# A change to a kernel

A Trainium2 kernel in raw Bass. Each change is traced through the code before it is run; then its result is given, and at the end why.

## The inputs

From the reference program:

~~~python
kernel_name = 'mk_conv_seq_d2_conv_nchw192_r2_9e36c9'
~~~

The reference program's inputs, by name, type and shape:

~~~text
x: float32 [8, 96, 64, 64]
L0_conv_plk_filter: float32 [96, 1, 17, 17]
L0_conv_bn1_gamma: float32 [96]
L0_conv_bn1_beta: float32 [96]
L0_conv_bn1_mean: float32 [96]
L0_conv_bn1_var: float32 [96]
L0_conv_pw_weight: float32 [96, 96]
L0_conv_bn2_gamma: float32 [96]
L0_conv_bn2_beta: float32 [96]
L0_conv_bn2_mean: float32 [96]
L0_conv_bn2_var: float32 [96]
L0_conv_se_w1: float32 [32, 96]
L0_conv_se_b1: float32 [32]
L0_conv_se_w2: float32 [96, 32]
L0_conv_se_b2: float32 [96]
L0_conv_gamma: float32 [1]
L1_conv_ln_g: float32 [96]
L1_conv_ln_b: float32 [96]
L1_conv_W_in: float32 [96, 384]
L1_conv_conv_w: float32 [192, 4]
L1_conv_conv_b: float32 [192]
L1_conv_W_xproj: float32 [192, 38]
L1_conv_W_dt: float32 [6, 192]
L1_conv_b_dt: float32 [192]
L1_conv_A_log: float32 [192, 16]
L1_conv_D: float32 [192]
L1_conv_W_out: float32 [192, 96]
~~~

## The kernel

This version passes the check below. Parts that the changes do not touch are left out, as marked.

~~~python
from contextlib import ExitStack
from functools import partial
import concourse.bass as bass
from concourse import mybir
F32 = mybir.dt.float32
BF16 = mybir.dt.bfloat16
ALU = mybir.AluOpType
ACT = mybir.ActivationFunctionType
AX_X = mybir.AxisListType.X
P = 128
B, C, H, W = 8, 96, 64, 64
L = H * W
# ... lines 13 to 16 left out
XH = W // 2
SHIFTS = PAD + 1
NEAR = PAD // 2
XP = XH + 2 * NEAR
CB = 4
BATCHES = C // CB
FCOLS = SHIFTS * 2
FROWS = 2 * K
YG = 4
NYG = H // YG
DI = 192
HALF = DI // 2
DS = 16
DR = 6
DCONV = 4
T = 1024
SL = 512
NS = L // SL
CHUNKS = L // T
HALO = DCONV - 1
XN = T + 2 * HALO
GC = P // DS
UNITS = DI // GC
HU = UNITS // 2
QN = 32 // GC
# ... lines 42 to 48 stand in the diff
    if when is True or not isinstance(when, (bool, int)) or when:
        eng.wait_ge(sem, count)
def over_slices(eng, *stages):
    most = max(lead for lead, _ in stages)
    def image(b, last=False):
        for s in range(NS):
            for lead, what in stages:
                if s + lead < NS:
                    what(b, s + lead)
                elif not last:
                    what(b + 1, s + lead - NS)
    for s in range(most):
        for lead, what in stages:
            if s >= most - lead:
                what(0, s - (most - lead))
    image(0)
    with eng.Fori(1, B - 1) as b:
        image(b)
    image(B - 1, last=True)
def after(eng, sem, count):
    if not isinstance(count, int) or count > 0:
        eng.wait_ge(sem, count)
def load_exp_ln(nc):
    nc.scalar.add_instruction(mybir.InstLoadActFuncSet(name=nc.get_next_instruction_name(), act_func_set_id=EXP_LN, ins=[], outs=[]))
def convolution(nc, d, hs):
    with ExitStack() as ctx:
        def sb(name, shape, dt=F32):
            return ctx.enter_context(nc.sbuf_tensor(name, shape, dt))
        def sem(name):
            return ctx.enter_context(nc.semaphore(name))
# ... lines 79 to 92 left out
        pw = [ctx.enter_context(nc.psum_tensor(f"pw{i}", [P, SL], F32)) for i in range(2)]
        pc = [ctx.enter_context(nc.psum_tensor(f"pc{i}", [P, SL], F32)) for i in range(CB)]
# ... lines 95 to 109 left out
        after = [range(NYG // CB * i, NYG // CB * (i + 1)) for i in range(CB)]
        with nc.Block() as block:
# ... lines 112 to 140 left out
            def evacuate_weights(eng, copy, s, buf, bank, yg, batches_before):
                if batches_before is not None:
# ... lines 143 to 171 left out
            def _(dve):
# ... lines 173 to 179 left out
                nc.vector.scalar_tensor_tensor(filt_tmp, upper(f), masks[:, 0:1], f, ALU.mult, ALU.add).then_inc(filt_step, 1)
                dve.wait_ge(filt_step, 1)
                nc.vector.scalar_tensor_tensor(f, upper(filt_tmp), masks[:, 1:2], filt_tmp, ALU.mult, ALU.add).then_inc(filt_step, 1)
# ... lines 183 to 185 left out
                nc.vector.tensor_tensor(scale[:, :], bnt[:, 1, :], bnp[:, 0, :], ALU.mult).then_inc(bn_dve, 1)
                dve.wait_ge(bn_dve, 2)
                nc.vector.tensor_tensor(bnt[:, 2, :], scale[:, :], bnp[:, 2, :], ALU.mult).then_inc(bn_dve, 1)
# ... lines 189 to 193 left out
                def batch_norm(s, buf, loads):
                    dve.wait_ge(x_in[buf], 16 * loads)
                    for c in range(CB):
                        at = s * CB + c
                        last = nc.vector.tensor_scalar(xpad[buf][:, c, :, NEAR:NEAR + XH], xraw[buf][:, c, :, :],
                                                       scale[:, bass.ds(at, 1)], shift[:, bass.ds(at, 1)], ALU.mult, ALU.add)
                    last.then_inc(x_ready, 1)
                def next_norm(i, par):
                    wait(dve, conv_done[1 - par], CB * (i + par), True)
# ... lines 203 to 239 left out
def pointwise(nc, d, hs, gate):
    with ExitStack() as ctx:
        def sb(name, shape, dt=F32):
            return ctx.enter_context(nc.sbuf_tensor(name, shape, dt))
        def sem(name):
            return ctx.enter_context(nc.semaphore(name))
# ... lines 246 to 263 left out
        pt = [ctx.enter_context(nc.psum_tensor(f"pt{i}", [P, SL], F32)) for i in range(2)]
        pp = [ctx.enter_context(nc.psum_tensor(f"pp{i}", [P, SL], F32)) for i in range(2)]
        ps = [ctx.enter_context(nc.psum_tensor(f"ps{i}", [P, SL], F32)) for i in range(2)]
# ... lines 267 to 279 left out
        loads = [(ident[:, :], d["ident"]), (wpw[:, :], d["pw_t"]), (se1[:, :], d["se_w1_t"]), (se2[:, :], d["se_w2_t"]),
                 (b1[:, :], d["se_b1"].unsqueeze(1)), (b2[:, :], d["se_b2"].unsqueeze(1)),
                 (gam[:, :], d["gamma"].partition_broadcast(C))]
        loads += [(bn[:, i:i + 1], d["bn2_" + n].unsqueeze(1)) for i, n in enumerate(("gamma", "beta", "mean", "var"))]
        with nc.Block() as block:
            @block.sync
            def _(sp):
                for dst, src in loads:
# ... lines 288 to 294 left out
            def _(pe):
                pe.wait_ge(p_in, 16 * len(loads))
# ... lines 297 to 316 left out
            def _(dve):
# ... lines 318 to 321 left out
                nc.vector.tensor_tensor(bt[:, 2:3], bt[:, 1:2], bn[:, 0:1], ALU.mult).then_inc(bn_v, 1)
                dve.wait_ge(bn_v, 2)
                nc.vector.tensor_tensor(bt[:, 1:2], bt[:, 2:3], bn[:, 2:3], ALU.mult).then_inc(bn_v, 1)
# ... lines 325 to 334 left out
                nc.vector.tensor_scalar(mean[:, :], mean[:, :], 1.0 / L, None, ALU.mult).then_inc(se_mean, 1)
                dve.wait_ge(se_sig, 1)
                nc.vector.tensor_scalar(gate[:, :], sig[:, :], gam[:, 0:1], None, ALU.mult)
            @block.scalar
            def _(act):
                act.wait_ge(p_in, 16 * len(loads))
# ... lines 341 to 355 left out
def normalise(nc, d, gate):
    RING = 8
    NM = 4
    with ExitStack() as ctx:
        def sb(name, shape, dt=F32):
            return ctx.enter_context(nc.sbuf_tensor(name, shape, dt))
        def sem(name):
            return ctx.enter_context(nc.semaphore(name))
# ... lines 364 to 376 left out
        pm = [ctx.enter_context(nc.psum_tensor(f"pm{i}", [P, SL], F32)) for i in range(NM)]
        pv = [ctx.enter_context(nc.psum_tensor(f"pv{i}", [P, SL], F32)) for i in range(NM)]
# ... lines 379 to 381 left out
        stored = [sem(f"ln_stored{i}") for i in range(RING)]
# ... lines 383 to 393 left out
        with nc.Block() as block:
            @block.sync
            def _(sp):
# ... lines 397 to 409 left out
                for r in range(RING):
                    sp.wait_ge(stored[r], 16 * (B * NS // RING))
            @block.vector
            def _(dve):
# ... lines 414 to 416 left out
                def add(b, s):
# ... lines 418 to 420 left out
                    nc.vector.scalar_tensor_tensor(x1[:, r, :], h_in[:, r, :], gate[:, bass.ds(b, 1)], x_in[:, r, :],
                                                   ALU.mult, ALU.add).then_inc(added, 1)
# ... lines 423 to 428 left out
                def gain(b, s):
                    r = s % RING
                    dve.wait_ge(scaled, NS * b + s + 1)
                    after(dve, stored[r], 16 * (NS // RING * b + s // RING))
                    nc.vector.tensor_scalar(xo[:, r, :], xs[:, r, :], lng[:, 0:1], lng[:, 1:2], ALU.mult, ALU.add).then_inc(affine, 1)
# ... lines 434 to 447 left out
            def _(act):
# ... lines 449 to 462 left out
                def store(b, s):
                    act.wait_ge(affine, NS * b + s + 1)
                    act.dma_start(xn[b, :, HALO + s * SL:HALO + (s + 1) * SL], xo[:, s % RING, :]).then_inc(stored[s % RING], 16)
                over_slices(act, (4, square), (3, invert), (0, store))
            @block.gpsimd
            def _(pool):
                def scale(b, s):
# ... lines 470 to 473 left out
                    nc.gpsimd.tensor_tensor(xs[:, r, :], xc[:, r, :], rs[:, r, :], ALU.mult).then_inc(scaled, 1)
# ... lines 475 to 487 left out
def weights(nc, d, w):
    with ExitStack() as ctx:
        def sb(name, shape, dt=F32):
            return ctx.enter_context(nc.sbuf_tensor(name, shape, dt))
        def sem(name):
            return ctx.enter_context(nc.semaphore(name))
# ... lines 494 to 499 left out
        a_log = sb("a_log", [P, QN, UNITS])
# ... lines 501 to 505 left out
        loads = []
        for tap, lo, hi, j, at in tap_rows():
            rows = slice(at, at + hi - lo)
            loads.append((w_in[rows, j, :], d["w_in"][lo:hi, 0:DI]))
            loads.append((taps[rows, j, :], d["conv_taps"][tap * DI:(tap + 1) * DI].partition_broadcast(hi - lo)))
        for col, at, h, lo, hi in channel_rows():
            rows = slice(at, at + hi - lo)
            loads.append((wx[rows, col, :], d["w_x"][lo:hi, h, :]))
            for k, name in enumerate(("conv_b", "dt_b", "skip")):
                loads.append((vectors[rows, k, col, :], d[name][lo:hi, :]))
        loads += [(w["dt"][64 * s:64 * s + DR, :], d["w_dt"]) for s in range(2)]
        loads.append((ident[:, 0:P], d["ident"]))
        loads += [(ident[64 * s:64 * s + 64, P:DI], d["ident"][0:64, 0:64]) for s in range(2)]
        loads += [(states[i * DS:(i + 1) * DS, :], d["ident"][0:DS, 0:DS]) for i in range(3)]
        for k in range(QN):
            rows = slice(32 * k, 32 * k + 32)
            loads.append((w["gather"][rows, :], d["gather"].rearrange("(g s) n -> g s n", s=DS)[:, 0:4, 32 * k:32 * k + 32]))
            for q in range(QN):
                loads.append((a_log[rows, q, :], d["a_log"].rearrange("(g s) n -> g s n", s=DS)[:, 4 * q:4 * q + 4, :]))
        with nc.Block() as block:
            @block.sync
            def _(sp):
                for dst, src in loads[0::2]:
                    sp.dma_start(dst, src).then_inc(w_loaded, 16)
            @block.scalar
            def _(act):
                for dst, src in loads[1::2]:
                    act.dma_start(dst, src).then_inc(w_loaded, 16)
                act.wait_ge(w_loaded, 16 * len(loads))
# ... lines 535 to 539 left out
                nc.scalar.mul(w["a"][:, :], w["a"][:, :], -1.0)
            @block.vector
            def _(dve):
                nc.vector.memset(w["low"][:, :, :], 0.0).then_inc(low_zero, 1)
                dve.wait_ge(w_loaded, 16 * len(loads))
                nc.vector.tensor_tensor(w["conv"][:, :, :], w_in[:, :, :], taps[:, :, :], ALU.mult)
                for q in range(QN):
                    nc.vector.tensor_copy(w["spread"][:, q, :].rearrange("p (c s) -> p c s", s=4),
                                          states[:, 4 * q:4 * q + 4].unsqueeze(1).broadcast_to([3 * DS, 32, 4]))
                dve.wait_ge(low_zero, 1)
                nc.vector.tensor_copy(w["low"][:, :, 0:DR], wx[:, :, 0:DR])
                nc.vector.tensor_copy(w["low"][:, :, 32:64], wx[:, :, DR:])
                for k, to in enumerate((w["conv_b"], w["dt_b"], skip)):
                    for col, at, h, lo, hi in channel_rows():
                        rows = slice(at, at + hi - lo)
                        last = nc.vector.tensor_copy(to[rows, col:col + 1], vectors[rows, k, col, h:h + 1])
                last.then_inc(skip_ready, 1)
                dve.wait_ge(skip_ready, 1)
                nc.vector.tensor_scalar(w["skip"][:, 0:P], ident[:, 0:P], skip[:, 0:1], None, ALU.mult)
                nc.vector.tensor_scalar(w["skip"][:, P:DI], ident[:, P:DI], skip[:, 1:2], None, ALU.mult)
def scan(nc, d, w):
    with ExitStack() as ctx:
        def sb(name, shape, dt=F32):
            return ctx.enter_context(nc.sbuf_tensor(name, shape, dt))
        def sem(name):
# ... lines 565 to 575 stand in the diff
        b_rep = {q: sb(f"b_rep{q}", [P, T]) for q in POOL_QUADS}
        stack_b = pair("stack_b", lambda n: sb(n, [3 * DS, T]))
        decay = [sb(f"decay{i}", [P, T]) for i in range(NDA)]
        drive_p = pair("drive_p", lambda n: sb(n, [P, T]))
        hring = [sb(f"hring{i}", [P, T]) for i in range(NHR)]
        hc = [sb(f"hc{i}", [P, T]) for i in range(NHC)]
        carry = sb("carry", [P, 2, UNITS])
        ends = sb("ends", [P, 3, UNITS])
        xn = sb("xn", [P, 3, T])
        xc = sb("xc", [P, T + SL])
        xa = pair("xa", lambda n: sb(n, [P, T + SL]))
        low = sb("low", [P, SL])
        y_sb = sb("y_sb", [P, SL])
        soft = sb("soft", [P, T + SL])
# ... lines 590 to 596 stand in the diff
        b_spread = sem("b_spread")
        decay_ready = sem("decay_ready")
        drive_ready = sem("drive_ready")
        pool_drive = sem("pool_drive")
        scanned = sem("scanned")
        kept = sem("kept")
        carried = sem("carried")
        c_applied = sem("c_applied")
        summed = sem("summed")
        y_ready = sem("y_ready")
        y_stored = sem("y_stored")
        xn_in = sem("xn_in")
        prep_done = sem("prep_done")
        prep_out = sem("prep_out")
        silu_done = sem("silu_done")
        soft_step = sem("soft_step")
        dt_ready = sem("dt_ready")
        u_ready = sem("u_ready")
        b_split = sem("b_split")
        bc_stored = sem("bc_stored")
        b_raw_in = sem("b_raw_in")
        b_split_stored = sem("b_split_stored")
        stack_in = pair("stack_in")
        c_in = [sem(f"c_in{q}") for q in range(QN)]
        b_in = {q: sem(f"b_in{q}") for q in POOL_QUADS}
        dt_stored = pair("dt_stored")
        u_stored = pair("u_stored")
        dt_in = pair("dt_in")
        u_in = pair("u_in")
# ... lines 626 to 628 left out
        PART = (slice(0, SL), slice(SL, T), slice(T, T + SL))
        HALVES = (slice(0, T), slice(T, T + SL))
        SILU_AT = 0
        LOW_AT = 2
        DT_AT = (4, 5, 6)
        CONV_AT = ((8, 9, 10), (12, 13, 14), (16, 17, 18))
        SUM_AT = (6, 11)
        U_AT = (8, 13)
        BSPLIT_AT = 10
        XN_AT = 2
        BC_AT, B_RAW_AT, B_SPLIT_STORE_AT, STACK_AT = 4, 7, 12, 15
        B_AT = tuple(11 + i for i in range(len(POOL_QUADS)))
        C_AT = (16, 18, 20, 22)
        DT_STORE_AT = (7, 13)
        U_STORE_AT = (9, 15)
        TAP_ROWS = tap_rows()
        NG = UNITS // 8
        Y_STORE_AT = tuple(8 * (g + 1) + 2 if g < NG - 1 else UNITS for g in range(NG))
        NPD = len(BY_POOL)
        NDD = UNITS - NPD
        def by_dve(n):
            return sum(1 for m in range(n) if m not in BY_POOL)
        def by_pool(n):
            return n - by_dve(n)
        def drives(n, pn):
            return NDD * pn + by_dve(n + 1)
        def pool_drives(n, pn):
# ... lines 656 to 661 stand in the diff
        def earlier(lag, u, n, it, dr):
            if isinstance(u, int) and u < lag:
                return None
            if n >= lag:
                return u - lag, n - lag, it, dr
            return u - lag, n - lag + UNITS, it - (1 - dr), 1 - dr
        def later(lead, u, n, it, dr):
            if n + lead < UNITS:
                return u + lead, n + lead, it, dr
            return u + lead, n + lead - UNITS, it + dr, 1 - dr
        def run(eng, *tasks):
            for kind, pn in (("conv", 0), ("prep", 0), ("conv", 1)):
                for m in range(UNITS):
                    for has, what in tasks:
                        if has == kind:
                            what(m, pn, 0, pn)
            for n in range(LEAD):
                for kind, what in tasks:
                    if kind == "front":
                        what(n, n, 0, 0)
            with eng.Fori(0, ITERS) as it:
                for dr in range(2):
                    p = 2 * it + dr
                    for m in range(UNITS):
                        n = m + LEAD
                        where = (n, it, dr) if n < UNITS else (n - UNITS, it + dr, 1 - dr)
                        for kind, what in tasks:
                            if kind == "front":
                                what(UNITS * p + n, *where)
                            elif kind == "back":
                                what(m, p, it, dr)
                            elif kind == "prep":
                                what(m, p + 1, it + dr, 1 - dr)
                            else:
                                what(m, p + 2, it + 1, dr)
                    for kind, what in tasks:
                        if kind == "back":
                            what(UNITS, p, it, dr)
        with nc.Block() as block:
            @block.sync
            def _(sp):
                def ready(*counts):
                    return [c if isinstance(c, int) else sp.snap(sp.to_reg(c)) for c in counts]
# ... lines 705 to 708 left out
                def load_dt(u, n, it, dr):
                    pn = 2 * it + dr
                    stored, free = ready(16 * 4 * (pn + 1), u - 8)
                    if n == 0:
                        sp.wait_ge(dt_stored[0], stored)
                    if n == 16:
                        sp.wait_ge(dt_stored[1], stored)
                    wait(sp, decay_ready, free, not isinstance(u, int) or u >= 16)
                    r, _ = place(n, dr)
                    sp.dma_start(dt_rep[r][:, :, :].rearrange("p b t -> p (b t)"), rows_by_four(d["dt_scr"][dr], n // 8)).then_inc(dt_in[r], 16)
                def load_u(u, n, it, dr):
                    pn = 2 * it + dr
                    was = earlier(9, u, n, it, dr)
                    first = isinstance(u, int) and u < 16
                    counts = (0, 0) if first else (drives(was[1], 2 * was[2] + was[3]), pool_drives(was[1], 2 * was[2] + was[3]))
                    stored, dve_free, pool_free = ready(16 * 4 * (pn + 1), *counts)
                    if n == 0:
                        sp.wait_ge(u_stored[0], stored)
                    if n == 16:
                        sp.wait_ge(u_stored[1], stored)
                    wait(sp, drive_ready, dve_free, not first)
                    wait(sp, pool_drive, pool_free, not first)
                    r, _ = place(n, dr)
                    sp.dma_start(u_rep[r][:, :, :].rearrange("p b t -> p (b t)"), rows_by_four(d["u_scr"][dr], n // 8)).then_inc(u_in[r], 16)
                def front(u, n, it, dr):
                    if isinstance(u, int) and u == 0:
# ... lines 735 to 738 left out
                    if n % 8 == 2:
                        load_u(*later(6, u, n, it, dr))
                def conv(m, pn, it, dr):
                    if m == XN_AT:
                        it = it if isinstance(it, int) else it % ITERS
                        wait(sp, prep_done, NPREP * (pn - 1) + 3, not isinstance(pn, int) or pn > 0)
                        for tap, lo, hi, j, at in TAP_ROWS:
                            first = tokens(it, dr) + (tap if dr == 0 else 2 * HALO - tap)
                            sp.dma_start(xn[at:at + hi - lo, j, :], d["xn_scr"][it // CHUNKS, lo:hi, bass.ds(first, T)]).then_inc(xn_in, 16)
                def prep(m, pn, it, dr):
                    first = isinstance(pn, int)
                    bc = d["bc_scr"][dr]
                    if m == BC_AT:
                        out, = ready(NPREP * pn + 4)
                        sp.wait_ge(prep_out, out)
                        for s in range(2):
                            sp.dma_start(bc[:, s * SL:(s + 1) * SL], low[64 * s + 32:64 * s + 64, :]).then_inc(bc_stored, 16)
                    if m == B_RAW_AT:
                        stored, free = ready(32 * (pn + 1), 16 * pn)
                        sp.wait_ge(bc_stored, stored)
                        wait(sp, b_split_stored, free, pn)
                        sp.dma_start(b3[:, 0, :], bc[0:DS, :].rearrange("s (g c) -> (s g) c", c=P)).then_inc(b_raw_in, 16)
                    if m == B_SPLIT_STORE_AT:
                        made, = ready(2 * (pn + 1))
# ... lines 763 to 769 stand in the diff
                    for k, q in enumerate(POOL_QUADS):
                        if m == B_AT[k]:
                            last = max(n for n in BY_POOL if n % 8 // 2 == q)
                            free, = ready(pool_drives(last, pn - 1))
                            wait(sp, pool_drive, free, not first)
                            sp.dma_start(b_rep[q][:, :], bc[4 * q:4 * q + 4, :].unsqueeze(0).broadcast_to([32, 4, T])).then_inc(b_in[q], 16)
                    for q in range(QN):
                        if m == C_AT[q]:
                            free, = ready(UNITS * (pn - 1) + 8 * (NG - 1) + 2 * q + 2)
                            wait(sp, c_applied, free, not first)
                            sp.dma_start(c_rep[q][:, :], bc[DS + 4 * q:DS + 4 * q + 4, :].unsqueeze(0).broadcast_to([32, 4, T])).then_inc(c_in[q], 16)
                    for h in range(2):
                        if m == DT_STORE_AT[h]:
                            made, free = ready(2 * pn + h + 1, UNITS * (pn - 1))
                            sp.wait_ge(dt_ready, made)
                            wait(sp, decay_ready, free, not first)
                            for j in range(4):
                                rows = slice(32 * j, 32 * j + 32)
                                if h == 0:
                                    sp.dma_start(d["dt_scr"][dr][j // 2, :, j % 2, :], dt_sb[rows, 0:T]).then_inc(dt_stored[h], 16)
                                else:
                                    steps = slice(j // 2 * SL, j // 2 * SL + SL)
                                    sp.dma_start(d["dt_scr"][dr][2, :, j % 2, steps], dt_sb[rows, T:]).then_inc(dt_stored[h], 16)
                        if m == U_STORE_AT[h]:
                            made, dve_free, pool_free = ready(2 * pn + h + 1, NDD * (pn - 1), NPD * (pn - 1))
                            sp.wait_ge(u_ready, made)
                            wait(sp, drive_ready, dve_free, not first)
                            wait(sp, pool_drive, pool_free, not first)
# ... lines 798 to 804 left out
                def back(m, p, it, dr):
                    if m in Y_STORE_AT:
                        g = Y_STORE_AT.index(m)
                        made, = ready(NG * p + g + 1)
                        sp.wait_ge(y_ready, made)
                        for b in range(2):
                            for i in range(2):
                                at = 32 * (2 * b + i)
                                row = 32 * (2 * g + b)
                                sp.dma_start(d["y_scr"][dr][it // CHUNKS, row:row + 32, bass.ds(tokens(it, dr) + i * SL, SL)],
                                             y_sb[at:at + 32, :]).then_inc(y_stored, 16)
                run(sp, ("front", front), ("prep", prep), ("conv", conv), ("back", back))
                LAST = 2 * ITERS
                sp.wait_ge(y_stored, 16 * 4 * NG * LAST)
                sp.wait_ge(xn_in, 96 * (LAST + 2))
                sp.wait_ge(b_raw_in, 16 * (LAST + 1))
                sp.wait_ge(stack_in[0], 16 * (ITERS + 1))
                for q in range(QN):
                    sp.wait_ge(c_in[q], 16 * (LAST + 1))
                for q in POOL_QUADS:
                    sp.wait_ge(b_in[q], 16 * (LAST + 1))
                for h in range(2):
                    sp.wait_ge(dt_stored[h], 16 * 4 * (LAST + 1))
                    sp.wait_ge(u_stored[h], 16 * 4 * (LAST + 1))
                dt_loads = (UNITS * LAST + LEAD + 7) // 8 + 1
                u_loads = (UNITS * LAST + LEAD + 5) // 8 + 1
                for r in range(2):
                    sp.wait_ge(dt_in[r], 16 * len(range(r, dt_loads, 2)))
                    sp.wait_ge(u_in[r], 16 * len(range(r, u_loads, 2)))
# ... lines 834 to 851 stand in the diff
                        return
                    g = m // 8
                    if m % 2:
                        n0 = m - 1
                        pe.wait_ge(c_applied, UNITS * p + n0 + 2)
                        if n0 % 8 == 0:
                            pe.wait_ge(y_ready, NG * p + g)
                        for n in (n0, n0 + 1):
                            _, q, b = group(n)
                            for i in range(2):
                                at = 32 * (2 * b + i)
                                last = nc.tensor.matmul(y_ps[at:at + 32, :], w["gather"][:, :], hc[n % NHC][:, i * SL:(i + 1) * SL],
                                                        start=(q == 0), stop=(q == QN - 1))
                        last.then_inc(summed, 2)
                    if m % 8 == SKIP_AT:
                        for b in range(2):
                            for i in range(2):
                                at = 32 * (2 * b + i)
                                if g < 2:
                                    rows, cols, steps = slice(0, P), slice(64 * g + 32 * b, 64 * g + 32 * b + 32), PART[i]
                                else:
                                    rows, cols, steps = slice(64 * i, 64 * i + 64), slice(P + 32 * b, P + 32 * b + 32), PART[2]
                                nc.tensor.matmul(y_ps[at:at + 32, :], w["skip"][rows, cols], xa[dr][rows, steps], start=False, stop=False)
                def conv(m, pn, it, dr):
                    for g in range(3):
# ... lines 877 to 879 left out
                        if j == 0:
                            if g == 0:
                                pe.wait_ge(xn_in, 96 * (pn + 1))
                            wait(pe, prep_out, NPREP * pn + g, not isinstance(pn, int) or pn + g > 0)
                        if g < 2:
                            mm = nc.tensor.matmul(prep_ps[:, :], w["conv"][:, j, 0:P], xn[:, j, PART[g]], start=(j == 0), stop=(j == 2))
                        else:
                            for s in range(2):
                                mm = nc.tensor.matmul(prep_ps[64 * s:64 * s + 64, :], w["conv"][:, j, P:DI], xn[:, j, PART[s]],
                                                      start=(j == 0), stop=(j == 2))
                        if j == 2:
                            mm.then_inc(prep_done, 1)
                def prep(m, pn, it, dr):
                    if m == LOW_AT:
                        pe.wait_ge(silu_done, pn + 1)
                        pe.wait_ge(prep_out, NPREP * pn + 3)
                        for s in range(2):
                            nc.tensor.matmul(prep_ps[64 * s:64 * s + 64, :], w["low"][:, 0, :], xa[dr][:, PART[s]], start=True, stop=False)
                        for s in range(2):
                            rows = slice(64 * s, 64 * s + 64)
                            mm = nc.tensor.matmul(prep_ps[rows, :], w["low"][rows, 1, :], xa[dr][rows, PART[2]], start=False, stop=True)
                        mm.then_inc(prep_done, 1)
                    if m in DT_AT:
                        g = DT_AT.index(m)
                        pe.wait_ge(prep_out, NPREP * pn + 4 + g)
                        if g < 2:
                            rows = slice(64 * g, 64 * g + DR)
                            mm = nc.tensor.matmul(prep_ps[:, :], w["dt"][rows, 0:P], low[rows, :], start=True, stop=True)
                        else:
                            for s in range(2):
                                rows = slice(64 * s, 64 * s + DR)
                                mm = nc.tensor.matmul(prep_ps[64 * s:64 * s + 64, :], w["dt"][rows, P:DI], low[rows, :], start=True, stop=True)
                        mm.then_inc(prep_done, 1)
                run(pe, ("front", front), ("back", back), ("prep", prep), ("conv", conv))
            @block.scalar
            def _(act):
# ... lines 916 to 922 stand in the diff
                    r, loads = place(n, dr)
# ... lines 924 to 930 stand in the diff
                        at = drv * UNITS + (itv % CHUNKS) // (CHUNKS - 1) * ((2 - drv) * UNITS)
                        nc.scalar.copy(carry[:, drv, :], ends[:, :, :].rearrange("p d n -> p (d n)")[:, bass.ds(at, UNITS)]).then_inc(carried, 1)
                    if (was := earlier(NDA, u, n, it, dr)) is not None:
                        v, nv, itv, drv = was
                        if nv == 0:
                            wait(act, carried, 2 * itv + drv, not isinstance(v, int))
                        end = T - 1 if drv == 0 else 0
                        act.wait_ge(scanned, v + 1)
                        nc.scalar.copy(ends[:, drv, nv:nv + 1], hring[nv % NHR][:, end:end + 1]).then_inc(kept, 1)
                def conv(m, pn, it, dr):
                    for g in range(3):
                        if m == CONV_AT[g][-1]:
                            wait(act, silu_done, pn, pn)
                            act.wait_ge(prep_done, NPREP * pn + g + 1)
                            nc.scalar.activation(xc[:, PART[g]], prep_ps[:, :], ACT.Identity,
                                                 bias=w["conv_b"][:, g // 2:g // 2 + 1]).then_inc(prep_out, 1)
                def prep(m, pn, it, dr):
                    if m == SILU_AT:
                        wait(act, y_ready, NG * (pn - 1), pn)
                        wait(act, u_ready, 2 * (pn - 1), pn)
                        act.wait_ge(prep_out, NPREP * pn + 3)
                        nc.scalar.activation(xa[dr][:, :], xc[:, :], ACT.Silu).then_inc(silu_done, 1)
                        load_exp_ln(nc)
                    if m == LOW_AT:
                        act.wait_ge(prep_done, NPREP * pn + 4)
                        wait(act, bc_stored, 32 * pn, pn)
                        nc.scalar.copy(low[:, :], prep_ps[:, :]).then_inc(prep_out, 1)
                    if m in DT_AT:
                        g = DT_AT.index(m)
                        h = g // 2
                        if g != 1:
                            wait(act, u_ready, 2 * (pn - 1) + h + 1, pn)
                            wait(act, dt_stored[h], 64 * pn, pn)
                        act.wait_ge(prep_done, NPREP * pn + 5 + g)
                        nc.scalar.activation(soft[:, PART[g]], prep_ps[:, :], ACT.Abs, bias=w["dt_b"][:, h:h + 1])
                        nc.scalar.activation(dt_sb[:, PART[g]], prep_ps[:, :], ACT.Relu, bias=w["dt_b"][:, h:h + 1]).then_inc(prep_out, 1)
                        if g >= 1:
                            act.wait_ge(prep_out, NPREP * pn + 5 + g)
                            nc.scalar.activation(soft[:, HALVES[h]], soft[:, HALVES[h]], ACT.Exp, scale=-1.0).then_inc(soft_step, 1)
                            act.wait_ge(soft_step, 2 * (2 * pn + h) + 1)
                            nc.scalar.activation(soft[:, HALVES[h]], soft[:, HALVES[h]], ACT.Ln, bias=1.0).then_inc(soft_step, 1)
                def back(n, p, it, dr):
                    if n == 0 or n % 8:
                        return
                    g = n // 8 - 1
                    act.wait_ge(summed, NHC + UNITS * p + n)
                    act.wait_ge(y_stored, 64 * (NG * p + g))
                    nc.scalar.copy(y_sb[:, :], y_ps[:, :]).then_inc(y_ready, 1)
                act.wait_ge(zeroed, 1)
                load_exp_ln(nc)
                run(act, ("back", back), ("front", front), ("prep", prep), ("conv", conv))
            @block.vector
            def _(dve):
                nc.vector.memset(ends[:, 0:2, :], 0.0).then_inc(carried, 1)
# ... lines 985 to 1000 stand in the diff
                    wait(dve, kept, v - NHR + 1, not isinstance(v, int) or v >= NHR)
# ... lines 1002 to 1021 stand in the diff
                def drive(v, nv, itv, drv):
                    if nv not in BY_POOL:
                        return
                    g, q, b = group(nv)
                    r, loads = place(nv, drv)
                    k = by_pool(nv)
                    pool.wait_ge(u_in[r], 16 * (NG * itv + loads))
                    pool.wait_ge(b_in[q], 16 * (2 * itv + drv + 1))
                    was = BY_POOL[k - 2] if k >= 2 else BY_POOL[k - 2] - UNITS
                    wait(pool, scanned, v - (nv - was) + 1, not isinstance(v, int) or v >= nv - was)
                    nc.gpsimd.tensor_tensor(drive_p[k % 2][:, :], u_rep[r][:, b, :], b_rep[q][:, :], ALU.mult).then_inc(pool_drive, 1)
                def front(u, n, it, dr):
                    drive(*later(POOL_LEAD, u, n, it, dr))
                    if (was := earlier(C_LAG, u, n, it, dr)) is None:
                        return
                    v, nv, itv, drv = was
                    q = group(nv)[1]
                    if nv < 8 and nv % 2 == 0:
                        pool.wait_ge(c_in[q], 16 * (2 * itv + drv + 1))
                    pool.wait_ge(scanned, v + 1)
                    pool.wait_ge(summed, v + 1)
                    nc.gpsimd.tensor_tensor(hc[nv % NHC][:, :], hring[nv % NHR][:, :], c_rep[q][:, :],
                                            ALU.mult).then_inc(c_applied, 1)
                def prep(m, pn, it, dr):
                    for h in range(2):
# ... lines 1047 to 1049 left out
                        if m == U_AT[h]:
                            pool.wait_ge(dt_ready, 2 * pn + h + 1)
                            pool.wait_ge(silu_done, pn + 1)
                            wait(pool, u_stored[h], 64 * pn, pn)
                            nc.gpsimd.tensor_tensor(u_sb[:, HALVES[h]], dt_sb[:, HALVES[h]], xa[dr][:, HALVES[h]], ALU.mult).then_inc(u_ready, 1)
                    if m == BSPLIT_AT:
                        pool.wait_ge(b_raw_in, 16 * (pn + 1))
                        nc.gpsimd.tensor_tensor(b3[:, 1, :], b3[:, 0, :], upper(b3[:, 0, :]), ALU.subtract).then_inc(b_split, 1)
                        pool.wait_ge(b_split, 2 * pn + 1)
                        nc.gpsimd.tensor_tensor(b3[:, 2, :], b3[:, 1, :], upper(b3[:, 1, :]), ALU.subtract).then_inc(b_split, 1)
                run(pool, ("front", front), ("prep", prep))
def output(nc, d):
    with ExitStack() as ctx:
        def sb(name, shape, dt=F32):
            return ctx.enter_context(nc.sbuf_tensor(name, shape, dt))
        def sem(name):
            return ctx.enter_context(nc.semaphore(name))
# ... lines 1067 to 1077 left out
        pz = [ctx.enter_context(nc.psum_tensor(f"pz{i}", [P, 2 * SL], F32)) for i in range(2)]
        po = [ctx.enter_context(nc.psum_tensor(f"po{i}", [P, SL], F32)) for i in range(NO)]
# ... lines 1080 to 1088 left out
        with nc.Block() as block:
            @block.sync
            def _(sp):
                sp.dma_start(w_z[:, :], d["w_in"][:, DI:2 * DI]).then_inc(o_weights, 16)
                sp.dma_start(w_out[:, :, :], d["w_out"]).then_inc(o_weights, 16)
                def load(b, s):
# ... lines 1095 to 1097 left out
                    sl = slice(s * SL, (s + 1) * SL)
                    for t, src in ((yf, d["y_scr"][0]), (yb, d["y_scr"][1])):
                        sp.dma_start(t[:, r, :, :], src[b, :, sl].rearrange("(h c) t -> c h t", h=2)).then_inc(o_loaded[r], 16)
# ... lines 1101 to 1144 left out
            def _(dve):
                def multiply(b, s):
# ... lines 1147 to 1150 left out
                    nc.vector.tensor_tensor(yg[:, r, :, :], ys[:, r, :, :], sz[:, r, :, :], ALU.mult).then_inc(gated, 1)
                over_slices(dve, (0, multiply))
def mixer_weights(nc, ctx):
    shapes = {"conv": ([P, 3, DI], F32), "low": ([P, 2, 64], F32), "dt": ([64 + DR, DI], F32),
              "a": ([P, UNITS], F32),
              "spread": ([3 * DS, QN, P], BF16), "gather": ([P, 32], F32),
              "conv_b": ([P, 2], F32), "dt_b": ([P, 2], F32), "skip": ([P, DI], F32)}
    return {n: ctx.enter_context(nc.sbuf_tensor("w_" + n, s, t)) for n, (s, t) in shapes.items()}
def vision_mixer_kernel(nc, d):
# ... lines 1160 to 1166 left out
    with nc.sbuf_tensor("gate", [C, B], F32) as gate:
        with nc.sbuf_tensor("hs", [P, C * B * XH], F32) as hs:
# ... lines 1169 to 1171 left out
    with ExitStack() as ctx:
        w = mixer_weights(nc, ctx)
# ... lines 1174 to 1176 left out
def layout(inputs):
# ... lines 1178 to 1217 left out
    d["a_log"] = f["L1_conv_A_log"].reshape(UNITS, P).T
# ... lines 1219 to 1222 left out
    spread = np.zeros((3, 32, QN, GC, DS), np.float32)
    gather = np.zeros((GC, DS, QN, 32), np.float32)
    for r in range(32):
        spread[:, r, r // GC, r % GC, :] = 1.0
        gather[r % GC, :, r // GC, r] = 1.0
    d["spread"] = spread.reshape(HALF, QN * P)
# ... lines 1229 to 1243 left out
~~~

## The check

Each version is built for the chip and then run in the instruction-level simulator with its race detector on. The run must end, and the outputs must be finite and agree with the reference within bounds. A version can fail by a data race, a semaphore race, a deadlock, NaN or inf, wrong values, a read of memory that it has not written, or a refusal by the build. The simulator fills memory that was never written with NaN and refuses most reads of bytes that still belong to an earlier tile. The race detector takes semaphore waits and drains, with what follows from them, as order. Queue order serves between TensorE's matmuls and transposes, except in the row-tile case below; on another engine it does not order a compute instruction's write after an earlier compute instruction's read, whatever the distance. It also counts as data races, when nothing orders them, two engines on one PSUM bank and 32-partition quadrant, reads included; two matmuls from different row tiles of one tiling mode into one bank and quadrant; and two Pool instructions in which different Q7 cores both read or both write the same 16 partitions, the cores being counted from each operand's start partition. A wait on an engine's compute instruction covers its earlier compute instructions. Most reads of SBUF or PSUM bytes last written under another tensor's name are refused, padding included.

## Change 1, to the kernel above

~~~diff
--- before.py
+++ after.py
@@ -42,7 +42,7 @@
 ITERS = B * CHUNKS
 EXP_LN = 6
 LEAD = 6
-POOL_UNITS = (2, 6, 10, 23)
+POOL_UNITS = (2, 6, 10, 18)
 def upper(ap):
     return ap.bitcast(BF16)[:, 1::2]
 def wait(eng, sem, count, when=True):
@@ -565,11 +565,11 @@
             return ctx.enter_context(nc.semaphore(name))
         def pair(name, make=None):
             return [(make or sem)(f"{name}{i}") for i in range(2)]
-        DRIVE_LAG, SCAN_LAG, C_LAG = 1, 2, 3
+        C_LAG = 3
         BY_POOL = POOL_UNITS
         POOL_QUADS = tuple(sorted({n % 8 // 2 for n in BY_POOL}))
         POOL_LEAD = 2
-        NDA, NSLOT, NHR, NHC = 4, 3, 4, 6
+        NDA, NHR, NHC = 4, 4, 6
         dt_rep = pair("dt_rep", lambda n: sb(n, [P, 2, T]))
         u_rep = pair("u_rep", lambda n: sb(n, [P, 2, T]))
         c_rep = [sb(f"c_rep{q}", [P, T]) for q in range(QN)]
@@ -590,7 +590,8 @@
         dt_sb = sb("dt_sb", [P, T + SL])
         u_sb = sb("u_sb", [P, T + SL])
         b3 = sb("b3", [P, 3, P])
-        u_ps = [ctx.enter_context(nc.psum_tensor(f"u_ps{i}", [P, 2 * SL], F32)) for i in range(NSLOT)]
+        spread_ps = pair("spread_ps", lambda n: ctx.enter_context(nc.psum_tensor(n, [P, 2 * SL], F32)))
+        other_ps = ctx.enter_context(nc.psum_tensor("other_ps", [P, 2 * SL], F32))
         y_ps = ctx.enter_context(nc.psum_tensor("y_ps", [P, SL], F32))
         prep_ps = ctx.enter_context(nc.psum_tensor("prep_ps", [P, SL], F32))
         zeroed = sem("zeroed")
@@ -656,6 +657,18 @@
             return NPD * pn + by_pool(n + 1)
         def group(n):
             return n // 8, n % 8 // 2, n % 2
+        def in_other(n):
+            first = n - n % 2
+            return n == (first + 1 if first + 1 in BY_POOL and first not in BY_POOL else first)
+        def slot(n):
+            return other_ps if in_other(n) else spread_ps[n // 2 % 2]
+        def back_in_slot(n):
+            if not in_other(n):
+                return n - max(m for m in range(n // 2 * 2 - 4, n // 2 * 2 - 2) if not in_other(m % UNITS))
+            return n - max(m for m in range(n // 2 * 2 - 2, n // 2 * 2) if in_other(m % UNITS))
+        def spreads(n, pn):
+            return SPREADS * pn + sum(1 for m in range(0, n + 1, 2) if not (m in BY_POOL and m + 1 in BY_POOL))
+        SPREADS = sum(1 for m in range(0, UNITS, 2) if not (m in BY_POOL and m + 1 in BY_POOL))
         def place(n, dr):
             g = NG * dr + n // 8
             return g % 2, g // 2 + 1
@@ -763,7 +776,7 @@
                         sp.wait_ge(b_split, made)
                         sp.dma_start(d["split_scr"][dr].rearrange("i p c -> p i c"), b3[:, :, :]).then_inc(b_split_stored, 16)
                     if m == STACK_AT:
-                        stored, free = ready(16 * (pn + 1), NDD * (pn - 1))
+                        stored, free = ready(16 * (pn + 1), SPREADS * (pn - 1))
                         wait(sp, b_spread, free, not first)
                         sp.wait_ge(b_split_stored, stored)
                         sp.dma_start(stack_b[dr][:, :], d["split_scr"][dr].rearrange("i (s g) c -> (i s) (g c)", s=DS)).then_inc(stack_in[dr], 16)
@@ -834,18 +847,15 @@
             @block.tensor
             def _(pe):
                 def front(u, n, it, dr):
-                    if (was := earlier(DRIVE_LAG, u, n, it, dr)) is None:
+                    if n % 2 or (n in BY_POOL and n + 1 in BY_POOL):
                         return
-                    v, nv, itv, drv = was
-                    if nv in BY_POOL:
-                        return
-                    g, q, b = group(nv)
-                    if nv == 0:
-                        pe.wait_ge(stack_in[drv], 16 * (itv + 1))
-                    wait(pe, scanned, v - NSLOT + 1, not isinstance(v, int) or v >= NSLOT)
+                    g, q, b = group(n)
+                    if n == 0:
+                        pe.wait_ge(stack_in[dr], 16 * (it + 1))
+                    wait(pe, scanned, u - 2, not isinstance(u, int) or u >= 4)
                     for i in range(2):
                         sl = slice(i * SL, (i + 1) * SL)
-                        mm = nc.tensor.matmul(u_ps[nv % NSLOT][:, sl], w["spread"][:, q, :], upper(stack_b[drv][:, sl]), start=True, stop=True)
+                        mm = nc.tensor.matmul(spread_ps[n // 2 % 2][:, sl], w["spread"][:, q, :], upper(stack_b[dr][:, sl]), start=True, stop=True)
                     mm.then_inc(b_spread, 1)
                 def back(m, p, it, dr):
                     if m == UNITS:
@@ -916,7 +926,7 @@
                 def front(u, n, it, dr):
                     g, q, b = group(n)
                     by_pool_here = n in BY_POOL
-                    places = NSLOT if by_pool_here else NDA
+                    places = back_in_slot(n) if by_pool_here else NDA
                     wait(act, scanned, u - places + 1, not isinstance(u, int) or u >= places)
                     if n == CARRY_AT:
                         act.wait_ge(kept, u - CARRY_AT)
@@ -924,7 +934,7 @@
                     if n % 8 == 0:
                         act.wait_ge(dt_in[r], 16 * (NG * it + loads))
                     col = (2 * g + b) * QN + q
-                    to = u_ps[n % NSLOT] if by_pool_here else decay[by_dve(n) % NDA]
+                    to = slot(n) if by_pool_here else decay[by_dve(n) % NDA]
                     nc.scalar.activation(to[:, :], dt_rep[r][:, b, :], ACT.Exp, scale=w["a"][:, col:col + 1]).then_inc(decay_ready, 1)
                     if n == CARRY_AT:
                         _, _, itv, drv = earlier(CARRY_AT + 1, u, n, it, dr)
@@ -985,16 +995,18 @@
                 nc.vector.memset(carry[:, :, :], 0.0).then_inc(summed, NHC)
                 nc.vector.memset(ends[:, 2, :], 0.0).then_inc(zeroed, 1)
                 dve.wait_ge(zeroed, 1)
-                def drive(v, nv, itv, drv):
-                    if nv in BY_POOL:
+                def drive(u, n, it, dr):
+                    if n in BY_POOL:
                         return
-                    g, q, b = group(nv)
-                    slot = u_ps[nv % NSLOT]
-                    r, loads = place(nv, drv)
-                    if nv % 8 == 0:
-                        dve.wait_ge(u_in[r], 16 * (NG * itv + loads))
-                    dve.wait_ge(b_spread, drives(nv, 2 * itv + drv))
-                    nc.vector.tensor_tensor(slot[:, :], slot[:, :], u_rep[r][:, b, :], ALU.mult).then_inc(drive_ready, 1)
+                    g, q, b = group(n)
+                    r, loads = place(n, dr)
+                    if n % 8 == 0:
+                        dve.wait_ge(u_in[r], 16 * (NG * it + loads))
+                    if n % 2 == 0 or n - 1 in BY_POOL:
+                        dve.wait_ge(b_spread, spreads(n, 2 * it + dr))
+                    if in_other(n):
+                        wait(dve, scanned, u - back_in_slot(n) + 1, not isinstance(u, int) or u >= back_in_slot(n))
+                    nc.vector.tensor_tensor(slot(n)[:, :], spread_ps[n // 2 % 2][:, :], u_rep[r][:, b, :], ALU.mult).then_inc(drive_ready, 1)
                 def scan_unit(v, nv, itv, drv):
                     dve.wait_ge(decay_ready, v + 1)
                     wait(dve, c_applied, v - NHR + 1, not isinstance(v, int) or v >= NHR)
@@ -1002,20 +1014,20 @@
                     if nv == 0:
                         wait(dve, carried, 2 * itv + drv, not isinstance(v, int))
                     step = 1 if drv == 0 else -1
-                    slot = u_ps[nv % NSLOT]
                     if nv in BY_POOL:
                         dve.wait_ge(pool_drive, pool_drives(nv, 2 * itv + drv))
-                        factor, term = slot, drive_p[by_pool(nv) % 2]
+                        factor, term = slot(nv), drive_p[by_pool(nv) % 2]
                     else:
                         dve.wait_ge(drive_ready, drives(nv, 2 * itv + drv))
-                        factor, term = decay[by_dve(nv) % NDA], slot
+                        factor, term = decay[by_dve(nv) % NDA], slot(nv)
                     nc.vector.tensor_tensor_scan(hring[nv % NHR][:, ::step], factor[:, ::step], term[:, ::step],
                                                  carry[:, drv, nv:nv + 1], ALU.mult, ALU.add).then_inc(scanned, 1)
                 def front(u, n, it, dr):
-                    if (was := earlier(DRIVE_LAG, u, n, it, dr)) is not None:
-                        drive(*was)
-                    if (was := earlier(SCAN_LAG, u, n, it, dr)) is not None:
-                        scan_unit(*was)
+                    if n % 2 == 0:
+                        return
+                    for what in (drive, scan_unit):
+                        what(u - 1, n - 1, it, dr)
+                        what(u, n, it, dr)
                 run(dve, ("front", front))
             @block.gpsimd
             def _(pool):
~~~

### Trace

1. The diff, hunk by hunk.
 - `POOL_UNITS`: 23 becomes 18.
 - Constants: `DRIVE_LAG`, `SCAN_LAG` and `NSLOT` go; `C_LAG` 3, `NDA` 4, `NHR` 4 and `NHC` 6 stay.
 - PSUM: three `u_ps` become `spread_ps0`, `spread_ps1` and `other_ps`, each [P, 1024] fp32.
 - Helpers: `in_other`, `slot`, `back_in_slot`, `spreads`, `SPREADS`.
 - SP: the `stack_b` free count now uses `SPREADS`.
 - PE `front`: one spread per pair of units, waiting on `scanned`.
 - ACT `front`: a pool unit's decay goes to `slot(n)`, waiting by `back_in_slot`.
 - DVE: `drive` reads `spread_ps` and writes `slot(n)`; `front` works in pairs: drive, drive, scan, scan.

2. Constants and space. UNITS = 192/8 = 24, NG = 3, and T = 1024 gives two banks per large PSUM tensor. Three of them make 6 banks; `y_ps` and `prep_ps` add one each, 8 in all, as before. No SBUF tensor changes: `POOL_QUADS` was {1, 3} with 23 (23%8//2 = 3) and is {1, 3} with 18. NPD stays 4 and NDD stays 20.

3. Helpers by hand. Every pool unit is even, so `first + 1 in BY_POOL` is never true and `in_other` holds exactly for even n. Even units use `other_ps`; odd units use `spread_ps[n // 2 % 2]`. `back_in_slot` gives 2 for even n, and 4 for odd n (range n-5, n-4, the odd one taken). `SPREADS` is 12, `spreads(0,0)` = 1, `spreads(3,0)` = 2, `spreads(23,0)` = 12. Twelve pairs per pass is even, so the spread slots alternate across passes without a break.

4. Pool ring. Does `drive_p` survive 18? k is 0, 1, 2, 3 for units 2, 6, 10, 18; the predecessors are -14, -6, 2, 6, the units two earlier in the list. The `scanned` wait covers each, and four is even, so the parity holds over passes. `b_rep`: last users are 18 for q = 1 and 6 for q = 3, and `pool_drives` gives 4 and 2 in the pass. SP asks for unit 18 at m = 11, when Pool issues it at front n = 16, m = 10, with `u_rep` group 2 already requested at n = 10. That wait can be met.

5. PE overwriting `spread_ps`. `wait(pe, scanned, u - 2, ...)` at u = 4 asks for 2: units 0 and 1 scanned, hence both drives of that pair done, since the scan waits on `drive_ready`. At u = 24 it asks for 22, units 20 and 21 included, the previous users of slot 0. Each matmul covers 512 fp32 columns, one bank. Both units of a pair have the same q, so one spread has the right values for both. The `b_spread` count of 12 per pass agrees with SP's wait for `stack_b`.

6. ACT writing `other_ps`. Unit 2 waits `scanned >= 1`, unit 0 scanned. Unit 18 waits `scanned >= 17` in pass 0, unit 16 scanned. DVE's next write into `other_ps`, the drive of unit 4, waits `scanned >= 3`, so unit 2 has been read. Does ACT share a bank with DVE at that time? DVE may be scanning unit 1 out of `spread_ps0`, a separate pair of banks. The bank question closes on those two waits and on the scan's own wait for `decay_ready`.

7. Could the pairing deadlock? DVE's scan of u waits `c_applied >= u - 3`, unit u-4, which Pool reaches at its step u-1. Pool needs `summed >= u - 3`; with the initial 6, PE has backs up to unit u-10 to do, which its lead of 6 permits. PE's front u needs unit u-3 scanned, whose decay ACT made earlier and whose pair (u-4, u-3) had its spread four units before. ACT's wait for unit n-2 relates to a pair that needs no later decay than n-1. No cycle appears in the printed waits.

8. DVE drives, unit by unit, first pair (u = 1). `drive(0)`: n%8 == 0 waits `u_in`, then `b_spread >= 1`; `in_other(0)` is true but u = 0 skips the `scanned` wait. It runs `nc.vector.tensor_tensor(slot(n)[:, :], spread_ps[n // 2 % 2][:, :], u_rep[r][:, b, :], ALU.mult)`: reads `spread_ps0`, writes `other_ps`. One PSUM and one SBUF input, 4-byte output: legal.

9. `drive(1)` follows directly. n%8 is 1: no `u_in` wait. `n % 2 == 0 or n - 1 in BY_POOL` is false: no `b_spread` wait. `in_other(1)` is false: no `scanned` wait. The instruction reads and writes `spread_ps0` in place. Is the write ordered after `drive(0)`'s read of the same 1024 columns? The only mark of that read is its `drive_ready` increment, and `drive(1)` waits for none. `scan_unit(0)` waits for it, but only after `drive(1)` has been issued.

10. Does queue order serve? The check says that on an engine other than TensorE it does not order a write after an earlier read. The kernel pays for this elsewhere: ACT waits on its own `silu_done` before rewriting `xc`, and on its own `carried` before rewriting `ends`; `drive` itself waits on DVE's own `scanned` before rewriting `other_ps`. The Trainium skill, on the Vector engine, describes a DRAIN between operations, calls it a start-to-start gap and not a visibility fence, and counts no order from it here.

11. Does a later pair escape? Pair (2, 3): unit 2 is Pool's, so nothing reads `spread_ps1` before unit 3; clean. Pair (4, 5): unit 4 waits `scanned >= 3` and reads `spread_ps0`; unit 5 writes `spread_ps0` with no wait. Pair (22, 23) does the same now that 23 is no pool unit. Eight of the twelve pairs per pass have it.

12. The removed code had each unit's own slot, so the in-place multiply never overwrote what a previous DVE instruction read. The new sharing creates that hazard.

13. Weighing. Values, counts and progress look right, and on an in-order datapath the numbers might well come out right. The unordered write of `spread_ps` by the odd drive after the even drive's read is met at the first pair on every schedule, before anything else. The forecast is a data race.

Verdict before the run: it fails with a data race (chance of passing: 9 in 100).

### Result

The version passed the check. It also gave the right result on a Trainium2 chip.

## Why change 1 passed

A near version failed with a data race:

~~~text
RaceCondition: Single-core race (core 0)
WRITE(other_ps) without proper synchronization with prior op READ(other_ps) which is DVE instruction #702, but this WRITE is only synchronized with DVE instructions through #701.
[cut]
~~~

From that version to this one:

~~~diff
--- before.py
+++ after.py
@@ -43,5 +43,5 @@
 EXP_LN = 6
 LEAD = 6
-POOL_UNITS = (2, 6, 10, 23)
+POOL_UNITS = (2, 6, 10, 18)
 def upper(ap):
     return ap.bitcast(BF16)[:, 1::2]
@@ -1005,4 +1005,6 @@
                     if n % 2 == 0 or n - 1 in BY_POOL:
                         dve.wait_ge(b_spread, spreads(n, 2 * it + dr))
+                    if in_other(n):
+                        wait(dve, scanned, u - back_in_slot(n) + 1, not isinstance(u, int) or u >= back_in_slot(n))
                     nc.vector.tensor_tensor(slot(n)[:, :], spread_ps[n // 2 % 2][:, :], u_rep[r][:, b, :], ALU.mult).then_inc(drive_ready, 1)
                 def scan_unit(v, nv, itv, drv):
~~~

The place that could break is `other_ps`, which every even unit shares. `scan_unit(n - 2)` reads it; then `drive(n)` writes it on the same engine. `wait(dve, scanned, u - back_in_slot(n) + 1, ...)` orders the two: at unit 4 it asks for `scanned >= 3`, so unit 2 is scanned.

The near version lacked that line, and its message names a DVE read of `other_ps` and an unordered later write. The pair is likely `scan_unit` of unit 2 and `drive(4)`: the scan of unit 3 waits on `drive_ready`, which covers the drive of unit 3 (#701 on that reading), while the scan of unit 2 issued after it (#702) is covered by nothing. `POOL_UNITS` also differs there, but units 2 and 4 have the same roles under both tuples; the wait without 18 was not run.

The deciding rule is the check's, and the message fits it: VectorE queue order does not order a write after a read. `drive(1)` rewriting `spread_ps0` after `drive(0)` read it has no printed wait, yet passed. Likely its in-place read of the same columns replaces the earlier read in the detector; that is inference. The chip result was right, and the Trainium skill gives VectorE a strict FIFO queue, though it says that a next operation which is not held starts before the drain is over.

The trace in hindsight. Step 9 asked whether `drive(1)`'s write is ordered after `drive(0)`'s read, and steps 10 and 13 turned the lack of a wait into a failure "on every schedule". Its reading of the waits is right: none is printed. What it assumed is that the detector compares that write with `drive(0)`'s read even though `drive(1)` itself reads the same `spread_ps` columns. The result contradicts that. The code shows that the instruction is in place for odd units, unlike the even drive that writes `other_ps`, but it does not print how the detector treats this, so the stated check rule pointed to a data race.

Step 12's hazard was therefore not reported by the run. Its account of the removed code is also wrong: units three apart shared a `u_ps` slot, and what kept them apart was PE's wait on `scanned` before the matmul that refilled the slot, or, for a pool unit, ACT's wait on `scanned` before it wrote the decay there. Step 6 did find the access that mattered, the next DVE write into `other_ps`, and closed it correctly with `scanned >= 3`; the ranking then put the odd drive above it. The count of eight pairs in step 11 is right.

To carry over. When VectorE units come to share one PSUM tensor, check for a completion wait where a later instruction writes it without reading it, as `drive` does with `other_ps`. An in-place instruction after an earlier read passed here, so hold a race forecast on such a pair less firmly.
